# A change to a kernel

A Trainium2 kernel in raw Bass. Each change is traced through the code before it is run; then its result is given, and at the end why.

## The inputs

From the reference program:

~~~python
kernel_name = 'mk_decoder_preln_d2_seqx_r8_c05b1f'
~~~

The reference program's inputs, by name, type and shape:

~~~text
x: float32 [4, 256, 256]
ctx_512: float32 [4, 256, 64]
L0_attn_log_decay: float32 [16]
L0_attn_Wq: float32 [256, 256]
L0_attn_Wk: float32 [256, 256]
L0_attn_Wv: float32 [256, 256]
L0_attn_Wo: float32 [256, 256]
L0_attn_Wg1: float32 [256, 16]
L0_attn_Wg2: float32 [16, 256]
L0_attn_norm_w: float32 [256]
L0_xattn_W: float32 [1, 128]
L0_xattn_b: float32 [1]
L0_ffn_gate_w: float32 [16, 256]
L0_ffn_w1: float32 [16, 352, 256]
L0_ffn_w2: float32 [16, 256, 176]
L0_ffn_shared_w1: float32 [704, 256]
L0_ffn_shared_w2: float32 [256, 352]
L1_attn_wq: float32 [256, 256]
L1_attn_wk: float32 [256, 256]
L1_attn_wv: float32 [256, 256]
L1_attn_wo: float32 [256, 256]
L1_xattn_Wq: float32 [2048, 256]
L1_xattn_w_kc_q: float32 [16, 128, 192]
L1_xattn_w_kc_kv: float32 [16, 128, 64]
L1_xattn_W_qr: float32 [16, 192, 64]
L1_xattn_W_kr: float32 [16, 64, 64]
L1_xattn_Wo: float32 [256, 2048]
L1_ffn_gate_w: float32 [16, 256]
L1_ffn_w13: float32 [16, 352, 256]
L1_ffn_w2: float32 [16, 256, 176]
L1_ffn_sw13: float32 [704, 256]
L1_ffn_sw2: float32 [256, 352]
~~~

## The kernel

This version passes the check below. Parts that the changes do not touch are left out, as marked.

~~~python
from contextlib import ExitStack
import numpy as np
import concourse.bass as bass
from concourse import mybir
F32 = mybir.dt.float32
F32R = mybir.dt.float32r
BF16 = mybir.dt.bfloat16
ALU = mybir.AluOpType
ACT = mybir.ActivationFunctionType
AX = mybir.AxisListType.X
P = 128
D = 256
NB, SEQ = 4, 256
TILES = NB * SEQ // P
KD = D // P
HEADS, HD = 16, 16
EPS = 1e-5
NEG = -1e30
HALF = 512
E, TOP_K, INNER, SHARED = 16, 6, 176, 352
CHUNKS = -(-(E * INNER + SHARED) // P)
PACK = 4 * 128 + 256 + 128
RING = 5
XH, XK, XQ, XR, XC = 16, 128, 192, 64, 64
GROUPS = XH // 4
LO = XQ // 2
def pack_layout():
    at, n = {}, 0
    for name, width in (("wq", 4 * D), ("kcq", 4 * XQ), ("qrT", 2 * 4 * LO), ("krT", 4 * XC), ("kckv", 4 * XC), ("woT", 4 * D)):
        at[name] = (n, n + width)
        n += width
    return at, n
XP, XPACK = pack_layout()
def cx_layout():
    at, n = {}, 0
    for name, width in (("cosq", 3 * 2 * SEQ), ("sinq", 3 * 2 * SEQ), ("coskv", SEQ), ("sinkv", SEQ), ("gmask", 6)):
        at[name] = (n, n + width)
        n += width
    return at, n
CX, CX_W = cx_layout()
STAGES = 6
def const_layout():
    at, n = {}, 0
    for name, width in (("ident", 128), ("dist", SEQ), ("causal", SEQ), ("neg_qs", 128),
                        ("even", 1), ("odd", 1), ("even_s", 1), ("odd_s", 1), ("block_ones", 128), ("ones", 128),
                        ("cos", SEQ), ("sin", SEQ)):
        at[name] = (n, n + width)
        n += width
    return at, n
CONST, CONST_W = const_layout()
def build(nc, d, out, stages):
    with ExitStack() as ctx:
        def sb(name, shape, dt=F32, c=ctx):
            return c.enter_context(nc.sbuf_tensor(name, shape, dt))
        def sem(name):
            return ctx.enter_context(nc.semaphore(name))
        ps = ctx.enter_context(nc.psum_tensor("ps", [P, 8, 512], F32))
        X = sb("X", [P, TILES, D])
# ... lines 59 to 67 left out
        def k(name):
            a, b = CONST[name]
            return cst[:, a:b]
        ident = k("ident")
# ... lines 72 to 82 left out
        phase = ExitStack()
        with phase:
# ... lines 85 to 93 left out
            with ExitStack() as layer0:
                DT = sb("DT", [P, HEADS, SEQ], c=layer0)
# ... lines 96 to 110 left out
        phase = ExitStack()
        with phase:
            xTh = sb("xTh", [P, KD, 2, HALF], F32R, c=phase)
            xTl = sb("xTl", [P, KD, 2, HALF], F32R, c=phase)
            raw = sb("raw", [P, RING, PACK], c=phase)
            whi = sb("whi", [P, RING, PACK], F32R, c=phase)
            wlo = sb("wlo", [P, RING, PACK - 128], F32R, c=phase)
            sl = sb("sl", [P, 2, HALF], c=phase)
            h1 = sb("h1", [P, 2, HALF], c=phase)
            h2 = sb("h2", [P, 2, HALF], c=phase)
            ahi = sb("ahi", [P, 2, HALF], F32R, c=phase)
            alo = sb("alo", [P, 2, HALF], F32R, c=phase)
            CT = sb("CT", [64, 2, HALF], F32R, c=phase)
            gwr = sb("gwr", [P, KD, E], c=phase)
            gwh = sb("gwh", [P, KD, E], F32R, c=phase)
            gwl = sb("gwl", [P, KD, E], F32R, c=phase)
            lgT = sb("lgT", [E, 2, HALF], c=phase)
            nmx = sb("nmx", [P, TILES], c=phase)
            lgs = sb("lgs", [P, TILES, E], c=phase)
            ex = sb("ex", [P, TILES, E], c=phase)
            den = sb("den", [P, 2, TILES], c=phase)
            prob = sb("prob", [P, TILES, 18], c=phase)
            v8 = sb("v8", [P, TILES, 8], c=phase)
            left = sb("left", [P, TILES, 18], c=phase)
            comb = sb("comb", [P, TILES, 17], c=phase)
            zeros = sb("zeros", [P, HALF], F32R, c=phase)
            yS = sb("yS", [P, 2, 2, HALF], c=phase)
        phase = ExitStack()
        with phase:
            Aw = sb("Aw", [P, GROUPS, KD, 2, 4 * LO], c=phase)
            Gm = sb("Gm", [P, GROUPS, 2, 4, 128], c=phase)
            MM = sb("MM", [P, GROUPS, 2, D], c=phase)
# ... lines 143 to 159 left out
        def kx(name):
            a, b = CX[name]
            return cx[:, a:b]
# ... lines 163 to 189 left out
        f_pe_xt, f_hi, f_lo, f_lgT, f_lgTs, f_lg, f_d, f_ex, f_v, f_combT, f_cth, f_ctl = map(
            sem, ("f_pe_xt", "f_hi", "f_lo", "f_lgT", "f_lgTs", "f_lg", "f_d", "f_ex", "f_v", "f_combT", "f_cth", "f_ctl"))
        f_gw, f_gwh, f_gwl = map(sem, ("f_gw", "f_gwh", "f_gwl"))
        f_ones = sem("f_ones")
        raw_in = [[sem(f"raw_in{l}_{u}") for u in range(RING)] for l in range(2)]
        w_hi, w_lo = [[sem(f"{n}{l}") for l in range(2)] for n in ("w_hi", "w_lo")]
        s_g, s_u, s_c, s_silu, s_t2, s_t3, s_ahi, s_alo, s_y = [
            [sem(f"{n}{l}") for l in range(2)] for n in ("s_g", "s_u", "s_c", "s_silu", "s_t2", "s_t3", "s_ahi", "s_alo", "s_y")]
        f_ys, f_yt = sem("f_ys"), sem("f_yt")
        block = ctx.enter_context(nc.Block())
        N_FV = 24
        HALVES = 2 * NB
        SLOTS = 6
        FIRST = (4, 4)
        TURN = (4, 3)
        def score_bank(l, n):
            return FIRST[l] + n % TURN[l]
        def value_bank(l, b, m):
            return m if l else 2 * (b % 2) + m
        def norm_seq(n, b):
            return (b, NB + 2 * b, NB + 2 * b + 1)[n] if n < 3 else NB * n + b
        def out_bank(l, b):
            return 7 if l else 2 * (b % 2) + 1
        UNITS = NB * GROUPS
        def blocks(eng):
            with eng.Fori(0, CHUNKS // RING - 1) as i:
                yield i, False
            yield CHUNKS // RING - 1, True
        @block.sync
        def _(sp):
            xf = d["x"].rearrange("b n d -> (b n) d").rearrange("(t p) d -> p t d", p=P)
            for b in range(NB):
                sp.dma_start(X[:, 2 * b:2 * b + 2, :], xf[:, 2 * b:2 * b + 2, :]).then_inc(x_loaded[b], 16)
            sp.dma_start(xb_l[:, :, :], d["xb_l"]).then_inc(xb_loaded, 16)
            sp.dma_start(xb_r[:, :, :], d["xb_r"]).then_inc(xb_loaded, 16)
# ... lines 225 to 232 left out
            for l in range(2):
# ... lines 234 to 236 left out
                W = d[f"ffn{l}"]
# ... lines 238 to 241 left out
                with sp.Fori(0, CHUNKS // RING - 1) as i:
                    for u in range(RING):
                        c = i * RING + u
                        sp.wait_ge(w_lo[l], c + 1)
                        sp.dma_start(raw[:, u, :], W[bass.ds(c + RING, 1), :, :].rearrange("a p n -> p (a n)")).then_inc(raw_in[l][u], 16)
                if l == 0 and stages >= 5:
                    sp.wait_ge(x_done, 8 * 3)
# ... lines 249 to 262 left out
        def _(v):
            def norm(n, b):
                norm_statistics(n, b)
                normalise(n, b)
# ... lines 267 to 280 left out
            def normalise(n, b):
                two = slice(2 * b, 2 * b + 2)
                v.wait_ge(norm_sd, norm_seq(n, b) + 1)
                v.reciprocal(rstd[:, two], sd[:, two]).then_inc(norm_rstd, 1)
                v.wait_ge(norm_rstd, norm_seq(n, b) + 1)
                for t in (2 * b, 2 * b + 1):
                    v.tensor_scalar(xn[:, t, :], X[:, t, :], mv[:, t, 0:1], rstd[:, t:t + 1],
                                    ALU.subtract, ALU.mult).then_inc(norm_done, 1)
            def flat(x):
                return x.rearrange("p m s -> p (m s)")
            def project0(b):
                v.wait_ge(sig_done, 3 * b + 1)
                v.tensor_tensor(flat(qT[:, b]), ps[:, 0, :], sg[:, 0, :], ALU.mult).then_inc(q_ready, 1)
                v.wait_ge(sig_done, 3 * b + 2)
                v.scalar_tensor_tensor(flat(kE[:, b]), ps[:, 1, :], k("even"), sg[:, 1, :], ALU.mult, ALU.mult).then_inc(k_ready, 1)
                v.scalar_tensor_tensor(flat(kO[:, b]), ps[:, 1, :], k("odd"), sg[:, 1, :], ALU.mult, ALU.mult).then_inc(k_ready, 1)
                v.wait_ge(sig_done, 3 * b + 3)
                if b == 0:
                    v.wait_ge(pad_ready, 1)
                for st in range(2):
                    v.tensor_tensor(vpad[:, 2 * b + st, :, 0:HD], ps[:, 2, 256 * st:256 * st + 256].rearrange("p (h e) -> p h e", h=HEADS),
                                    sg[:, 2, 256 * st:256 * st + 256].rearrange("p (h e) -> p h e", h=HEADS), ALU.mult).then_inc(v_ready, 1)
            def project1(b):
                for j, tab in enumerate(("cos", "sin", "cos", "sin")):
                    v.wait_ge(pe_f, 4 * b + j + 1)
                    if b >= 1:
                        v.wait_ge(q_ready if j < 2 else k_sum, 4 + b if j < 2 else b)
                    v.tensor_tensor(sg[:, j, :].rearrange("p (m s) -> p m s", m=2), ps[:, j, :].rearrange("p (m s) -> p m s", m=2),
                                    k(tab).unsqueeze(1).to_broadcast([P, 2, SEQ]), ALU.mult).then_inc(rope_done, 1)
            def reciprocals(b):
                v.wait_ge(p_done, SLOTS * (HALVES + 2 * b + 2))
                v.reciprocal(prec_q[:, :], psum_q[:, b % 2, :]).then_inc(rec_ready, 1)
            def spread_reciprocals(b):
                v.wait_ge(rec_ready, 2 * NB + b + 1)
                if b >= 1:
                    v.wait_ge(pe_ss, HALVES + 2 * b)
                v.tensor_copy(prec_r[:, :, :], prec_q[:, :].unsqueeze(2).to_broadcast([P, 32, 32])).then_inc(spread_ready, 1)
            def scaled(l, b, m):
                if b >= 1:
                    v.wait_ge(pe_out, NB * l + b)
                if l == 0:
                    v.wait_ge(rec_ready, 2 * b + m + 1)
                    for e in range(2):
                        c = slice(256 * e, 256 * e + 256)
                        v.scalar_tensor_tensor(on[:, 2 * m + e, :], og[:, m, c], normw[:, 2 * m + e:2 * m + e + 1], rrec[:, m, c],
                                               ALU.mult, ALU.mult).then_inc(on_ready, 1)
                else:
                    v.wait_ge(pe_ss, HALVES + 2 * b + m + 1)
                    v.tensor_tensor(on[:, 2 * m:2 * m + 2, :].rearrange("p e q -> p (e q)"), og[:, m, :], ps[:, m, :], ALU.mult).then_inc(on_ready, 2)
            def add_out(l, b):
                v.wait_ge(pe_out, NB * l + b + 1)
                for t in range(2):
                    v.tensor_tensor(X[:, 2 * b + t, :], X[:, 2 * b + t, :], ps[:, out_bank(l, b), 256 * t:256 * t + 256], ALU.add).then_inc(
                        x_done if l else x_part, 1)
            def bilinear(b):
                if b == 0:
                    v.wait_ge(xsig_ready, NB)
                for t in (2 * b, 2 * b + 1):
                    v.scalar_tensor_tensor(X[:, t, :], xsig[:, t, :], 0.6, X[:, t, :], ALU.mult, ALU.add).then_inc(xb_part, 1)
                for t in (2 * b, 2 * b + 1):
                    v.wait_ge(xb_part, t + 1)
                    v.wait_ge(norm_done, 2 * norm_seq(1, b) + t % 2 + 1)
                    v.scalar_tensor_tensor(X[:, t, :], xn[:, t, :], 1.0 - 0.6, X[:, t, :], ALU.mult, ALU.add).then_inc(x_done, 2)
            def decayed(u, j):
                n = SLOTS * u + j
                v.wait_ge(pe_s, n + 1)
                bank = ps[:, score_bank(0, n), :]
                if j < 4:
                    h = 8 * (j // 2) + 2 * (2 * (u % 2) + j % 2)
                    v.tensor_tensor(P0[:, u % 2, j, :, :], bank.rearrange("p (e q) -> p e q", e=2), DT[:, h:h + 2, :], ALU.mult).then_inc(p_done, 1)
                else:
                    h = 2 * (2 * (u % 2) + j - 4)
                    v.tensor_tensor(P1[:, u % 2, j - 4::2, :, :], bank.rearrange("p (m e q) -> p m e q", m=2, e=2),
                                    DT[:, :, 0:128].rearrange("p (m h) q -> p m h q", m=2)[:, :, h:h + 2, :], ALU.mult).then_inc(p_done, 1)
            def row_max(u, j):
                n = SLOTS * u + j
                v.wait_ge(pe_s, SLOTS * HALVES + n + 1)
                bank = ps[:, score_bank(1, n), :]
                if j < 2:
                    v.tensor_reduce(nm[:, u % 2, 0, j::2, :], bank.rearrange("p (m e s) -> p m e s", m=2, e=2), AX, ALU.max, negate=True).then_inc(max_done, 1)
                else:
                    v.tensor_reduce(nm[:, u % 2, 1, j - 2, :], bank.rearrange("p (e s) -> p e s", e=2), AX, ALU.max, negate=True).then_inc(max_done, 1)
            def copy_transposed(u, g):
                n = 4 * u + g
                v.wait_ge(pe_ta, n + 1)
                v.tensor_copy(P0[:, u % 2, g, :, :].rearrange("p e q -> p (e q)"), ps[:, 2 + n % 2, :]).then_inc(ta_copied, 1)
# ... lines 367 to 424 left out
            def experts(l):
                for kk in range(KD):
                    for hf in range(2):
                        n = 2 * kk + hf
                        v.wait_ge(f_hi, 4 * l + n + 1)
                        v.tensor_tensor(xTl[:, kk, hf, :], ps[:, n, :], xTh[:, kk, hf, :].bitcast(F32), ALU.subtract).then_inc(f_lo, 1)
                v.wait_ge(f_gwh, l + 1)
                v.tensor_tensor(gwl[:, :, :], gwr[:, :, :], gwh[:, :, :].bitcast(F32), ALU.subtract).then_inc(f_gwl, 1)
                for c in range(2):
                    split_lo(l, c, c)
                v.wait_ge(f_lg, l + 1)
                lg = ps[:, 6, 0:TILES * E].rearrange("p (t e) -> p t e", t=TILES)
                v.tensor_reduce(nmx[:, :], lg, AX, ALU.max, negate=True).then_inc(f_v, 1)
                base = N_FV * l
                v.wait_ge(f_v, base + 1)
                v.tensor_tensor(lgs[:, :, :], lg, nmx[:, :].unsqueeze(2).to_broadcast([P, TILES, E]), ALU.add).then_inc(f_d, 1)
                v.wait_ge(f_ex, l + 1)
                v.tensor_reduce(den[:, 0, :], ex[:, :, :], AX, ALU.add).then_inc(f_v, 1)
                v.memset(prob[:, :, E:18], -1.0).then_inc(f_v, 1)
                v.memset(comb[:, :, E:17], 1.0).then_inc(f_v, 1)
                v.wait_ge(f_v, base + 4)
                v.reciprocal(den[:, 1, :], den[:, 0, :]).then_inc(f_v, 1)
                v.wait_ge(f_v, base + 5)
                v.tensor_tensor(prob[:, :, 0:E], ex[:, :, :], den[:, 1, :].unsqueeze(2).to_broadcast([P, TILES, E]), ALU.mult).then_inc(f_v, 1)
                v.wait_ge(f_v, base + 6)
                for t in range(TILES):
                    v.max(v8[:, t, :], prob[:, t, 0:E]).then_inc(f_v, 1)
                v.wait_ge(f_v, base + 14)
                v.memset(v8[:, :, TOP_K:8], -1.0).then_inc(f_v, 1)
                v.wait_ge(f_v, base + 15)
                for t in range(TILES):
                    v.match_replace(left[:, t, :], v8[:, t, :], prob[:, t, :], 0.0).then_inc(f_v, 1)
                v.wait_ge(f_v, base + 23)
                v.tensor_tensor(comb[:, :, 0:E], prob[:, :, 0:E], left[:, :, 0:E], ALU.subtract).then_inc(f_v, 1)
                v.wait_ge(f_v, base + 24)
                if l == 1:
                    v.tensor_reduce(den[:, 0, :], comb[:, :, 0:E], AX, ALU.add).then_inc(f_v, 1)
                    v.wait_ge(f_v, base + 25)
                    v.tensor_scalar(den[:, 0, :], den[:, 0, :], 1e-20, None, ALU.add).then_inc(f_v, 1)
                    v.wait_ge(f_v, base + 26)
                    v.reciprocal(den[:, 1, :], den[:, 0, :]).then_inc(f_v, 1)
                    v.wait_ge(f_v, base + 27)
                    v.tensor_tensor(comb[:, :, 0:E], comb[:, :, 0:E], den[:, 1, :].unsqueeze(2).to_broadcast([P, TILES, E]), ALU.mult).then_inc(f_v, 1)
                for hf in range(2):
                    v.wait_ge(f_cth, 2 * l + hf + 1)
                    v.tensor_tensor(CT[32:49, hf, :], ps[0:17, 6 + hf, :], CT[0:17, hf, :].bitcast(F32), ALU.subtract).then_inc(f_ctl, 1)
                for i, last in blocks(v):
                    for u in range(2 * RING):
                        n = i * (2 * RING) + u
                        c = i * RING + u // 2
                        v.wait_ge(s_silu[l], n + 1)
                        v.wait_ge(s_u[l], n + 1)
                        v.tensor_tensor(h1[:, u % 2, :], ps[:, 5, :], sl[:, u % 2, :], ALU.mult).then_inc(s_t2[l], 1)
                        v.wait_ge(s_c[l], n + 1)
                        v.wait_ge(s_t2[l], n + 1)
                        v.tensor_tensor(h2[:, u % 2, :], ps[:, 6, :], h1[:, u % 2, :], ALU.mult).then_inc(s_t3[l], 1)
                        v.wait_ge(s_ahi[l], n + 1)
                        v.tensor_tensor(alo[:, u % 2, :], h2[:, u % 2, :], ahi[:, u % 2, :].bitcast(F32), ALU.subtract).then_inc(s_alo[l], 1)
                        if u % 2 == 0 and not (last and u // 2 + 2 >= RING):
                            split_lo(l, c + 2, (u // 2 + 2) % RING)
                for t in range(TILES):
                    v.wait_ge(f_yt, 4 * l + t // 2 + 1)
                    v.tensor_tensor(X[:, t, :], X[:, t, :], ps[:, 7 - t // 2, 256 * (t % 2):256 * (t % 2) + 256], ALU.add).then_inc(x_done, 1)
                    if l == 0 and t % 2:
                        norm_statistics(3, t // 2)
                    if l == 0 and t % 2 and t > 2:
                        normalise(3, t // 2 - 1)
                if l == 0:
                    normalise(3, NB - 1)
            def split_lo(l, c, slot):
                v.wait_ge(w_hi[l], c + 1)
                v.tensor_tensor(wlo[:, slot, :], raw[:, slot, 0:PACK - 128], whi[:, slot, 0:PACK - 128].bitcast(F32), ALU.subtract).then_inc(w_lo[l], 1)
            def cross():
                v.wait_ge(x_done, 8 * 4)
# ... lines 499 to 519 left out
                def rope(w, j):
                    n = 3 * w + j
                    v.wait_ge(x_q, n + 1)
                    if w >= 1:
                        v.wait_ge(x_qr, 2 * (n - 3) + 2)
                    v.tensor_tensor(r1[:, j, :], ps[:, n % 2, :], kx("cosq")[:, 512 * j:512 * j + 512], ALU.mult).then_inc(x_r, 1)
                    v.tensor_tensor(r2[:, j, :], ps[:, n % 2, :], kx("sinq")[:, 512 * j:512 * j + 512], ALU.mult).then_inc(x_r, 1)
                def row_max(w, n):
                    v.wait_ge(x_m, 4 * w + n + 1)
                    v.tensor_reduce(nmq[:, n // 2, n % 2, 0:2], ps[:, 3 + n % 2, :].rearrange("p (e s) -> p e s", e=2),
                                    AX, ALU.max, negate=True).then_inc(x_max, 1)
                def reciprocals(w):
                    v.wait_ge(x_p, 4 * w + 4)
                    v.reciprocal(rsum[:, :, :, :], sums[:, :, :, :]).then_inc(x_rec, 1)
                    v.wait_ge(x_rec, w + 1)
                    if w >= 1:
                        v.wait_ge(x_rt, w)
                    for st in range(2):
                        v.tensor_copy(rsumr[:, st, :, :, :], rsum[:, st, :, :].rearrange("p a e -> p e a").unsqueeze(3).to_broadcast([P, 2, 2, 64])).then_inc(x_rs, 1)
                def copy_transposed(w, k):
                    v.wait_ge(x_pt, 4 * w + k + 1)
                    v.tensor_copy(Px[:, k // 2, k % 2, :], ps[:, 5, :]).then_inc(x_ptv, 1)
                def contexts(w):
                    v.wait_ge(x_c, w + 1)
                    v.wait_ge(x_rcopied, w + 1)
                    if w >= 1:
                        v.wait_ge(x_o, w)
                    v.tensor_tensor(ctxS[:, :, :].rearrange("p e s -> p (e s)"), ps[:, 6, :], recx[:, :], ALU.mult).then_inc(x_ctx, 1)
                def add_output(b):
                    v.wait_ge(x_o, GROUPS * (b + 1))
                    for t in range(2):
                        v.tensor_tensor(X[:, 2 * b + t, :], X[:, 2 * b + t, :], ps[:, 7, 256 * t:256 * t + 256], ALU.add).then_inc(x_done, 1)
                    norm_statistics(5, b)
# ... lines 553 to 594 left out
        def _(a):
            def norm(n, b):
                if n == 0 and b == 0:
                    a.wait_ge(eps_ready, 1)
                a.wait_ge(norm_var, 2 * norm_seq(n, b) + 2)
                a.activation(sd[:, 2 * b:2 * b + 2], mv[:, 2 * b:2 * b + 2, 1], ACT.Sqrt, bias=epsc[:, 0:1]).then_inc(norm_sd, 1)
            def decay(heads):
                for h in heads:
                    a.activation(DT[:, h, :], k("dist"), ACT.Exp, scale=ld_bc[:, h:h + 1]).then_inc(dt_exp, 1)
            def transposed_tokens(i, b):
                a.wait_ge(pe_xt, i + 1)
                a.activation(xT4[:, :, b, :], ps[:, 7, :].rearrange("p (k s) -> p k s", k=KD), ACT.Copy).then_inc(xt_ready, 1)
            def attention0():
                transposed_tokens(0, 0)
                for b in range(NB):
# ... lines 610 to 619 left out
                    a.wait_ge(pe_g1, b + 1)
                    a.activation(g1S[:, b, :], ps[0:HD, 3, 0:SEQ], ACT.Copy).then_inc(g1_ready, 1)
                    if b < 2:
                        decay(range(8 * b, 8 * b + 8))
# ... lines 624 to 638 left out
            def gate(b):
                a.wait_ge(pe_gate, b + 1)
                a.activation(sgate[:, b, :, :], ps[:, 5:7, :], ACT.Sigmoid).then_inc(gate_ready, 1)
            def attention1():
                transposed_tokens(NB, 0)
                for b in range(NB):
# ... lines 645 to 649 left out
                    for st in range(2):
                        a.activation(vpad[:, 2 * b + st, :, 0:HD], ps[:, 6, 256 * st:256 * st + 256].rearrange("p (h e) -> p h e", h=HEADS),
                                     ACT.Copy).then_inc(v_ready, 1)
                for u in range(HALVES + 3):
                    for j in range(SLOTS):
                        if u < HALVES:
                            probabilities(u, j)
                        if j == 0 and 3 <= u <= HALVES + 1 and u % 2:
                            for m in range(2):
                                a.wait_ge(pe_o, HALVES + u - 1)
                                a.activation(og[:, m, :], ps[:, value_bank(1, 0, m), :], ACT.Copy).then_inc(og_ready, 1)
                        if j in (1, 3) and 1 <= u <= HALVES:
                            n = 2 * (u - 1) + j // 2
                            a.wait_ge(pe_tb, n + 1)
                            g = 2 * (j // 2)
                            a.activation(P1[:, (u - 1) % 2, g:g + 2, :, :].rearrange("p g e q -> p (g e q)"), ps[:, 7, :], ACT.Copy).then_inc(tb_copied, 1)
                        if u >= 4 and (u % 2, j) == (0, 1):
                            norm(4, u // 2 - 2)
# ... lines 668 to 681 left out
            def split_hi(l, c, slot, turn):
                a.wait_ge(raw_in[l][slot], 16 * (turn + 1))
                a.activation(whi[:, slot, :], raw[:, slot, :], ACT.Copy).then_inc(w_hi[l], 1)
            def experts(l):
                for kk in range(KD):
                    for hf in range(2):
                        n = 2 * kk + hf
                        a.wait_ge(f_pe_xt, 4 * l + n + 1)
                        a.activation(xTh[:, kk, hf, :], ps[:, n, :], ACT.Copy).then_inc(f_hi, 1)
                a.wait_ge(f_gw, 16 * (l + 1))
                a.activation(gwh[:, :, :], gwr[:, :, :], ACT.Copy).then_inc(f_gwh, 1)
                for c in range(2):
                    split_hi(l, c, c, 0)
                for hf in range(2):
                    a.wait_ge(f_lgT, 2 * l + hf + 1)
                    a.activation(lgT[:, hf, :], ps[0:E, 4 + hf, :], ACT.Copy).then_inc(f_lgTs, 1)
                a.wait_ge(f_d, l + 1)
                a.activation(ex[:, :, :], lgs[:, :, :], ACT.Exp).then_inc(f_ex, 1)
                for hf in range(2):
                    a.wait_ge(f_combT, 2 * l + hf + 1)
                    a.wait_ge(f_ones, 2 * (l + 1))
                    a.activation(CT[0:17, hf, :], ps[0:17, 6 + hf, :], ACT.Copy).then_inc(f_cth, 1)
                for i, last in blocks(a):
                    for u in range(2 * RING):
                        n = i * (2 * RING) + u
                        c = i * RING + u // 2
                        a.wait_ge(s_g[l], n + 1)
                        a.activation(sl[:, u % 2, :], ps[:, 4, :], ACT.Silu).then_inc(s_silu[l], 1)
                        a.wait_ge(s_t3[l], n + 1)
                        a.activation(ahi[:, u % 2, :], h2[:, u % 2, :], ACT.Copy).then_inc(s_ahi[l], 1)
                        if u % 2 == 0 and not (last and u // 2 + 2 >= RING):
                            split_hi(l, c + 2, (u // 2 + 2) % RING, i + (u // 2 + 2) // RING)
                for mt in range(2):
                    for hf in range(2):
                        a.wait_ge(s_y[l], 2 * CHUNKS + 1)
                        a.activation(yS[:, mt, hf, :], ps[:, 2 * mt + hf, :], ACT.Copy).then_inc(f_ys, 1)
                if l == 0:
                    for b in range(NB):
                        norm(3, b)
            def cross():
                a.wait_ge(x_done, 8 * 4)
                for hg in range(GROUPS):
                    for jj in range(4):
                        a.wait_ge(x_pea, 4 * hg + jj + 1)
                        a.activation(Aw[:, hg, :, :, LO * jj:LO * jj + LO], ps[:, jj, 0:2 * XQ].rearrange("p (k h f) -> p k h f", k=KD, h=2),
                                     ACT.Copy).then_inc(x_a, 1)
                    a.wait_ge(x_pem, hg + 1)
                    a.activation(MM[:, hg, :, :].rearrange("p e n -> p (e n)"), ps[:, 6, :], ACT.Copy).then_inc(x_mm, 1)
                    a.wait_ge(pe_xt, 8 + hg + 1)
                    a.activation(xT4[:, :, hg, :], ps[:, 7, :].rearrange("p (k s) -> p k s", k=KD), ACT.Copy).then_inc(xt_ready, 1)
                for w in range(UNITS):
                    a.wait_ge(x_t, w + 1)
                    a.activation(tS[:, :, :].rearrange("p e s -> p (e s)"), ps[:, 2, :], ACT.Copy).then_inc(x_ts, 1)
                    for n in range(4):
                        a.wait_ge(x_max, 4 * w + n + 1)
# ... lines 737 to 742 left out
                    for k in (0, 2):
                        a.wait_ge(x_pt, 4 * w + k + 1)
                        a.activation(Px[:, k // 2, k % 2, :], ps[:, 5, :], ACT.Copy).then_inc(x_pta, 1)
                    a.wait_ge(x_rt, w + 1)
                    if w >= 1:
                        a.wait_ge(x_ctx, w)
                    a.activation(recx[:, :], ps[:, 2, :], ACT.Copy).then_inc(x_rcopied, 1)
                    if w % GROUPS == 0 and w:
                        norm(5, w // GROUPS - 1)
# ... lines 752 to 770 left out
        def _(g):
            g.dma_start(ld_bc[:, :], d["ld"]).then_inc(ld_loaded, 16)
            g.memset(vpad[:, :, :, :], 0.0).then_inc(pad_ready, 1)
            g.wait_ge(dt_exp, HEADS)
            g.tensor_tensor(DT[:, :, :], DT[:, :, :], k("causal").unsqueeze(1).to_broadcast([P, HEADS, SEQ]), ALU.mult).then_inc(dt_ready, 1)
            def zero_fill(l):
                g.wait_ge(x_done, 8 * (2 + 3 * l))
                g.memset(CT[:, :, :].bitcast(F32), 0.0).then_inc(f_ones, 1)
                g.memset(zeros[:, :].bitcast(F32), 0.0).then_inc(f_ones, 1)
            if stages >= 3:
                zero_fill(0)
            if stages >= 4:
                g.wait_ge(x_done, 8 * 3)
                g.memset(vpad[:, :, :, :], 0.0).then_inc(pad_ready, 1)
                for b in range(NB):
                    g.wait_ge(rope_done, 4 * b + 2)
                    g.tensor_tensor(qT[:, b].rearrange("p m s -> p (m s)"), sg[:, 0, :], sg[:, 1, :], ALU.add).then_inc(q_ready, 1)
                    g.wait_ge(rope_done, 4 * b + 4)
                    if b >= 1:
# ... lines 790 to 806 left out
        def _(pe):
            def mm(o, l, r, start, stop):
                return pe.matmul(o, l, r, start=start, stop=stop, skip_group_check=True)
            def transposed_tokens(l, b):
                i = NB * l + b
                pe.wait_ge(norm_done, 8 * 3 * l + 2 * b + 2)
                if b >= 1:
                    pe.wait_ge(xt_ready, i)
                for kk in range(KD):
                    for t in range(2):
                        last = pe.transpose(ps[:, 7, 256 * kk + 128 * t:256 * kk + 128 * t + 128], xn[:, 2 * b + t, 128 * kk:128 * kk + 128], ident)
                last.then_inc(pe_xt, 1)
            def features(l, bank, j, b):
                w = (wqkv0, wqkv1)[l]
                for m in range(2):
                    for kk in range(KD):
                        last = mm(ps[:, bank, 256 * m:256 * m + 256], w[:, j, kk, 128 * m:128 * m + 128], xT4[:, kk, b, :], kk == 0, kk == KD - 1)
                return last
            def tokens(l, bank, j, b):
                w = (wqkv0, wqkv1)[l]
                for st in range(2):
                    for kk in range(KD):
                        last = mm(ps[:, bank, 256 * st:256 * st + 256], xT4[:, kk, b, 128 * st:128 * st + 128], w[:, j, kk, :], kk == 0, kk == KD - 1)
                return last
            def gate(b):
                pe.wait_ge(g1_ready, b + 1)
                if b >= 1:
                    pe.wait_ge(gate_ready, b)
                for grp in range(4):
                    last = mm(ps[:, 5 + grp // 2, 256 * (grp % 2):256 * (grp % 2) + 256], wg2[:, grp, :], g1S[:, b, :], True, True)
                last.then_inc(pe_gate, 1)
            def mixed_values(l, u):
                b = u // 2
                for st in range(2):
                    for m in range(2):
                        for e in range(2):
                            for gi in range(2):
                                g = 2 * (u % 2) + gi
                                last = mm(ps[32 * g:32 * g + 32, value_bank(l, b, m), 256 * e + 128 * st:256 * e + 256], vpad[:, 2 * b + st, 8 * m + 2 * g + e, :],
                                          (P0 if st == 0 else P1)[:, u % 2, 2 * m + gi, e, :], st == 0 and e == 0, st == 1)
                last.then_inc(pe_o, 1)
            def output(l, b):
                pe.wait_ge(on_ready, 4 * (NB * l + b) + 4)
                for t in range(2):
                    for grp in range(4):
                        last = mm(ps[:, out_bank(l, b), 256 * t:256 * t + 256], on[:, grp, 128 * t:128 * t + 128], wo_gap[:, l, grp, :], grp == 0, grp == 3)
                last.then_inc(pe_out, 1)
# ... lines 854 to 887 left out
            def transpose_a(u, g):
                n, par = 4 * u + g, u % 2
                pe.wait_ge(p_done, SLOTS * (HALVES + u) + 3 + g)
                if n >= 2:
                    pe.wait_ge(ta_copied, n - 1)
                for e in range(2):
                    pe.transpose(ps[:, 2 + n % 2, 256 * e:256 * e + 128], Q0[:, par, g, e, :], ident)
                    last = pe.transpose(ps[:, 2 + n % 2, 256 * e + 128:256 * e + 256], Q1[:, par, g, e, 0:128], ident)
                last.then_inc(pe_ta, 1)
            def transpose_b(u, half):
                n, par = 2 * u + half, u % 2
                if n >= 1:
                    pe.wait_ge(tb_copied, n)
                if half == 0 and u >= 3 and u % 2:
                    pe.wait_ge(x_done, 8 * 3 + 2 * ((u - 3) // 2) + 2)
                for c in range(4):
                    last = pe.transpose(ps[:, 7, 128 * c:128 * c + 128], Q1[:, par, 2 * half + c // 2, c % 2, 128:256], ident)
                last.then_inc(pe_tb, 1)
            def attention0():
# ... lines 907 to 934 left out
                for u in range(HALVES + 2):
                    for j in range(SLOTS):
# ... lines 937 to 955 left out
                        if b >= 0 and (u % 2, j) == (0, 4):
                            for m in range(2):
                                pe.wait_ge(sq_ready, 2 * b + m + 1)
                                mm(ps[:, value_bank(0, b, m), :], k("block_ones"), sq[:, m, :], True, True).then_inc(pe_ss, 1)
                        if b >= 0 and (u % 2, j) == (1, 4):
                            output(0, b)
# ... lines 962 to 1015 left out
            def experts(l):
                stage = 2 + 3 * l
                for kk in range(KD):
                    for hf in range(2):
                        for t in range(4):
                            pe.wait_ge(norm_done, 2 * norm_seq(stage, 2 * hf + t // 2) + t % 2 + 1)
                            last = pe.transpose(ps[:, 2 * kk + hf, 128 * t:128 * t + 128], xn[:, 4 * hf + t, 128 * kk:128 * kk + 128], ident)
                        last.then_inc(f_pe_xt, 1)
                pe.wait_ge(f_lo, 4 * (l + 1))
                pe.wait_ge(f_gwl, l + 1)
                for hf in range(2):
                    pairs = ((gwh, xTh), (gwl, xTh), (gwh, xTl))
                    for j, (w, x) in enumerate(pairs):
                        for kk in range(KD):
                            last = mm(ps[0:E, 4 + hf, :], w[:, kk, :], x[:, kk, hf, :], j + kk == 0, j == 2 and kk == 1)
                    last.then_inc(f_lgT, 1)
                pe.wait_ge(f_lgTs, 2 * (l + 1))
                for t in range(TILES):
                    last = pe.transpose(ps[:, 6, E * t:E * t + E], lgT[:, t // 4, 128 * (t % 4):128 * (t % 4) + 128], ident[0:E, 0:E])
                last.then_inc(f_lg, 1)
                pe.wait_ge(f_ones, 2 * (l + 1))
                for bank in range(4):
                    last = mm(ps[:, bank, :], zeros[:, 0:128], zeros[:, :], True, False)
                last.then_inc(s_y[l], 1)
                def gate_up(n, u):
                    slot, hf = u // 2 % RING, u % 2
                    pe.wait_ge(w_lo[l], nchunk(n, u) + 1)
                    pe.wait_ge(s_silu[l], n)
                    three(4, whi, wlo, slot, 0, hf).then_inc(s_g[l], 1)
                    pe.wait_ge(s_t2[l], n)
                    three(5, whi, wlo, slot, 256, hf).then_inc(s_u[l], 1)
                def three(bank, hi, lo, slot, col, hf):
                    first = True
                    for w, x in ((hi, xTh), (lo, xTh), (hi, xTl)):
                        for kk in range(KD):
                            last = mm(ps[:, bank, :], w[:, slot, col + 128 * kk:col + 128 * kk + 128], x[:, kk, hf, :], first, False)
                            first = False
                    return last
                def weights_of_experts(n, u):
                    pe.wait_ge(s_t3[l], n)
                    mm(ps[:, 6, :], whi[0:64, u // 2 % RING, PACK - 128:PACK], CT[:, u % 2, :], True, True).then_inc(s_c[l], 1)
                def down(n, u):
                    slot, hf = u // 2 % RING, u % 2
                    pe.wait_ge(s_alo[l], n + 1)
                    for mt in range(2):
                        for w, x in ((whi, ahi), (wlo, ahi), (whi, alo)):
                            last = mm(ps[:, 2 * mt + hf, :], w[:, slot, 512 + 128 * mt:640 + 128 * mt], x[:, u % 2, :], False, False)
                    last.then_inc(s_y[l], 1)
                def nchunk(n, u):
                    return cur[0] * RING + u // 2
                cur = [0]
                gate_up(0, 0)
                for t in range(TILES):
                    if t == 0:
                        pe.wait_ge(f_v, 24 if l == 0 else 24 + 28)
                    last = pe.transpose(ps[0:17, 6 + t // 4, 128 * (t % 4):128 * (t % 4) + 128], comb[:, t, :], ident)
                    if t % 4 == 3:
                        last.then_inc(f_combT, 1)
                pe.wait_ge(f_ctl, 2 * (l + 1))
                weights_of_experts(0, 0)
                for i, last in blocks(pe):
                    cur[0] = i
                    for u in range(2 * RING):
                        n = i * (2 * RING) + u
                        if not (last and u == 2 * RING - 1):
                            gate_up(n + 1, u + 1)
                            weights_of_experts(n + 1, u + 1)
                        down(n, u)
                pe.wait_ge(f_ys, 4 * (l + 1))
                for t in range(TILES):
                    for mt in range(2):
                        last = pe.transpose(ps[:, 7 - t // 2, 256 * (t % 2) + 128 * mt:256 * (t % 2) + 128 * mt + 128],
                                            yS[:, mt, t // 4, 128 * (t % 4):128 * (t % 4) + 128], ident)
                    if t % 2:
                        last.then_inc(f_yt, 1)
            def cross():
                def part_of(slot, name, rows=P):
                    a, b = XP[name]
                    return wx[0:rows, slot, a:b]
                pe.wait_ge(on_ready, 8 * NB)
                for hg in range(GROUPS):
# ... lines 1097 to 1121 left out
                    b = hg
                    pe.wait_ge(*((xt_ready, 8 + b) if b else (x_done, 8 * 4)))
                    pe.wait_ge(norm_done, 8 * 4 + 2 * b + 2)
                    for kk in range(KD):
# ... lines 1126 to 1136 left out
                def latent_queries(w, j):
                    b, hg, n = w // GROUPS, w % GROUPS, 3 * w + j
                    if n >= 2:
                        pe.wait_ge(x_r, 2 * (n - 2) + 2)
                    for part in range(2):
                        for kk in range(KD):
                            last = mm(ps[:, n % 2, 256 * part:256 * part + 256], Aw[:, hg, kk, part, 128 * j:128 * j + 128], xT4[:, kk, b, :], kk == 0, kk == 1)
                    last.then_inc(x_q, 1)
                def query_side(w):
                    pe.wait_ge(x_qr, 6 * w + 6)
                    if w >= 1:
                        pe.wait_ge(x_rcopied, w)
                    for pair in range(2):
                        n = 0
                        for piece in (2 * pair, 2 * pair + 1):
                            j = pair + piece % 2
                            for part in range(2):
                                last = mm(ps[:, 2, 256 * pair:256 * pair + 256], Gm[:, w % GROUPS, part, piece, :], qr[:, j, part, :], n == 0, n == 3)
                                n += 1
                    last.then_inc(x_t, 1)
                def max_scores(w, n):
                    st, ab = n // 2, n % 2
                    r = slice(64 * ab, 64 * ab + 64)
                    if n == 0:
                        pe.wait_ge(x_ts, w + 1)
                    if 4 * w + n >= 2:
                        pe.wait_ge(x_p, 4 * w + n - 1)
                    for pair in range(2):
                        last = mm(ps[:, 3 + ab, 256 * pair:256 * pair + 256], tS[r, pair, 128 * st:128 * st + 128], kvT[r, w // GROUPS, :], True, True)
                    last.then_inc(x_m, 1)
# ... lines 1167 to 1180 left out
                def transposed_reciprocals(w):
                    pe.wait_ge(x_rs, 2 * w + 2)
                    for pair in range(2):
                        for st in range(2):
                            last = pe.transpose(ps[:, 2, 256 * pair + 128 * st:256 * pair + 128 * st + 128], rsumr[:, st, pair, :, :].rearrange("p a c -> p (a c)"), ident)
                    last.then_inc(x_rt, 1)
                def weighted_contexts(w, k):
                    ab, lt = k // 2, k % 2
                    if k == 0 and w >= 1:
                        pe.wait_ge(x_ctx, w)
                    if lt:
                        pe.wait_ge(x_ptv, 2 * w + ab + 1)
                    else:
                        pe.wait_ge(x_pta, 2 * w + ab + 1)
                    last = mm(ps[:, 6, :], kvaug[:, 2 * (w // GROUPS) + lt, ab, :], Px[:, ab, lt, :], k == 0, k == 3)
                    if k == 3:
                        last.then_inc(x_c, 1)
                def output(w):
                    b, hg = w // GROUPS, w % GROUPS
                    pe.wait_ge(x_ctx, w + 1)
                    if w == 0:
                        pe.wait_ge(x_kvt, 2)
                    elif hg == 0:
                        pe.wait_ge(x_done, 8 * 4 + 2 * b)
                    for t in range(2):
                        for pair in range(2):
                            last = mm(ps[:, 7, 256 * t:256 * t + 256], ctxS[:, pair, 128 * t:128 * t + 128], MM[:, hg, pair, :],
                                      hg + t + pair == 0, hg == 3 and pair == 1)
                    last.then_inc(x_o, 1)
# ... lines 1210 to 1248 left out
    def put(name, a):
        lo, hi = CONST[name]
        c[:, lo:hi] = np.asarray(a, np.float32).reshape(P, hi - lo)
# ... lines 1252 to 1274 left out
    def put(name, a):
        lo, hi = CX[name]
        c[:, lo:hi] = np.asarray(a, np.float32).reshape(P, hi - lo)
    def angles(dim, feature):
        inv = np.float32(1.0) / np.float32(10000.0) ** (np.arange(0, dim, 2, dtype=np.float32) / np.float32(dim))
        return (pos * inv[feature // 2][..., None]).astype(np.float32)
# ... lines 1281 to 1292 left out
    def put(name, a):
        lo, hi = XP[name]
        o[:, 0:a.shape[1], lo:hi] = a.reshape(GROUPS, a.shape[1], hi - lo)
    def by_group(a, *axes):
        return a.reshape((GROUPS, 4) + a.shape[1:]).transpose(axes)
# ... lines 1298 to 1304 left out
def rows_to_lhs(w):
    return w.reshape(KD, P, -1).transpose(1, 0, 2)
def gap_rows(w):
    n = w.shape[1]
    o = np.zeros((4, 32, 4, n), w.dtype)
    w = w.reshape(2, 4, 2, HD, n)
    for m in range(2):
        for e in range(2):
            o[:, 0:HD, 2 * m + e] = w[m, :, e]
    return o.reshape(P, 4, n)
def expert_pack(w13, w2, s13, s2):
    total = CHUNKS * P
    flat = E * INNER
    def rows(experts, shared):
        o = np.zeros((total, D), np.float32)
        o[:flat] = experts.reshape(flat, D)
        o[flat:flat + SHARED] = shared
        return o
    g = rows(w13[:, :INNER], s13[:SHARED]).reshape(CHUNKS, P, KD, P)
    u = rows(w13[:, INNER:], s13[SHARED:]).reshape(CHUNKS, P, KD, P)
    dn = rows(w2.transpose(0, 2, 1), s2.T).reshape(CHUNKS, P, D)
    sel = np.zeros((total, P), np.float32)
    r = np.arange(total)
    e = np.where(r < flat, r // INNER, E)
    sel[r, e] = 1
    sel[r, 32 + e] = 1
    sel = sel.reshape(CHUNKS, P, P).transpose(0, 2, 1)
    g = g.transpose(0, 3, 2, 1).reshape(CHUNKS, P, 2 * P)
    u = u.transpose(0, 3, 2, 1).reshape(CHUNKS, P, 2 * P)
    return np.concatenate([g, u, dn, sel], axis=2)
def lay_out(i):
    i = {k: np.asarray(v) for k, v in i.items()}
    ctxT = i["ctx_512"].transpose(2, 0, 1)
# ... lines 1338 to 1363 left out
def kernel(**inputs):
# ... lines 1365 to 1370 left out
    for name, a in lay_out(inputs).items():
        a = _np.ascontiguousarray(a)
        arrays[f"in_{name}"] = a
        aps[name] = nc.dram_tensor(f"in_{name}", a.shape, _mybir.dt.from_np(a.dtype), kind="ExternalInput").ap()
    out = nc.dram_tensor("out", (NB, SEQ, D), F32, kind="ExternalOutput").ap()
# ... lines 1376 to 1379 left out
~~~

## The check

Each version is built for the chip and then run in the instruction-level simulator with its race detector on. The run must end, and the outputs must be finite and agree with the reference within bounds. A version can fail by a data race, a semaphore race, a deadlock, NaN or inf, wrong values, a read of memory that it has not written, or a refusal by the build. The simulator fills memory that was never written with NaN and refuses most reads of bytes that still belong to an earlier tile.

## Change 1, to the kernel above

~~~diff
--- before.py
+++ after.py
@@ -19,6 +19,7 @@
 HALF = 512
 E, TOP_K, INNER, SHARED = 16, 6, 176, 352
 CHUNKS = -(-(E * INNER + SHARED) // P)
+SHARED_CHUNKS = SHARED // P
 PACK = 4 * 128 + 256 + 128
 RING = 5
 XH, XK, XQ, XR, XC = 16, 128, 192, 64, 64
@@ -121,6 +122,7 @@
             ahi = sb("ahi", [P, 2, HALF], F32R, c=phase)
             alo = sb("alo", [P, 2, HALF], F32R, c=phase)
             CT = sb("CT", [64, 2, HALF], F32R, c=phase)
+            halves = sb("halves", [64, HALF], F32R, c=phase)
             gwr = sb("gwr", [P, KD, E], c=phase)
             gwh = sb("gwh", [P, KD, E], F32R, c=phase)
             gwl = sb("gwl", [P, KD, E], F32R, c=phase)
@@ -212,7 +214,8 @@
             return 7 if l else 2 * (b % 2) + 1
         UNITS = NB * GROUPS
         def blocks(eng):
-            with eng.Fori(0, CHUNKS // RING - 1) as i:
+            yield 0, False
+            with eng.Fori(1, CHUNKS // RING - 1) as i:
                 yield i, False
             yield CHUNKS // RING - 1, True
         @block.sync
@@ -465,9 +468,6 @@
                     v.reciprocal(den[:, 1, :], den[:, 0, :]).then_inc(f_v, 1)
                     v.wait_ge(f_v, base + 27)
                     v.tensor_tensor(comb[:, :, 0:E], comb[:, :, 0:E], den[:, 1, :].unsqueeze(2).to_broadcast([P, TILES, E]), ALU.mult).then_inc(f_v, 1)
-                for hf in range(2):
-                    v.wait_ge(f_cth, 2 * l + hf + 1)
-                    v.tensor_tensor(CT[32:49, hf, :], ps[0:17, 6 + hf, :], CT[0:17, hf, :].bitcast(F32), ALU.subtract).then_inc(f_ctl, 1)
                 for i, last in blocks(v):
                     for u in range(2 * RING):
                         n = i * (2 * RING) + u
@@ -480,6 +480,9 @@
                         v.tensor_tensor(h2[:, u % 2, :], ps[:, 6, :], h1[:, u % 2, :], ALU.mult).then_inc(s_t3[l], 1)
                         v.wait_ge(s_ahi[l], n + 1)
                         v.tensor_tensor(alo[:, u % 2, :], h2[:, u % 2, :], ahi[:, u % 2, :].bitcast(F32), ALU.subtract).then_inc(s_alo[l], 1)
+                        if isinstance(n, int) and n < 2:
+                            v.wait_ge(f_cth, 2 * l + n + 1)
+                            v.tensor_tensor(CT[32:49, n, :], ps[0:17, 7, :], CT[0:17, n, :].bitcast(F32), ALU.subtract).then_inc(f_ctl, 1)
                         if u % 2 == 0 and not (last and u // 2 + 2 >= RING):
                             split_lo(l, c + 2, (u // 2 + 2) % RING)
                 for t in range(TILES):
@@ -697,10 +700,6 @@
                     a.activation(lgT[:, hf, :], ps[0:E, 4 + hf, :], ACT.Copy).then_inc(f_lgTs, 1)
                 a.wait_ge(f_d, l + 1)
                 a.activation(ex[:, :, :], lgs[:, :, :], ACT.Exp).then_inc(f_ex, 1)
-                for hf in range(2):
-                    a.wait_ge(f_combT, 2 * l + hf + 1)
-                    a.wait_ge(f_ones, 2 * (l + 1))
-                    a.activation(CT[0:17, hf, :], ps[0:17, 6 + hf, :], ACT.Copy).then_inc(f_cth, 1)
                 for i, last in blocks(a):
                     for u in range(2 * RING):
                         n = i * (2 * RING) + u
@@ -709,6 +708,10 @@
                         a.activation(sl[:, u % 2, :], ps[:, 4, :], ACT.Silu).then_inc(s_silu[l], 1)
                         a.wait_ge(s_t3[l], n + 1)
                         a.activation(ahi[:, u % 2, :], h2[:, u % 2, :], ACT.Copy).then_inc(s_ahi[l], 1)
+                        if isinstance(n, int) and n < 2:
+                            a.wait_ge(f_combT, 2 * l + n + 1)
+                            a.wait_ge(f_ones, 3 * (l + 1))
+                            a.activation(CT[0:17, n, :], ps[0:17, 7, :], ACT.Copy).then_inc(f_cth, 1)
                         if u % 2 == 0 and not (last and u // 2 + 2 >= RING):
                             split_hi(l, c + 2, (u // 2 + 2) % RING, i + (u // 2 + 2) // RING)
                 for mt in range(2):
@@ -777,6 +780,7 @@
                 g.wait_ge(x_done, 8 * (2 + 3 * l))
                 g.memset(CT[:, :, :].bitcast(F32), 0.0).then_inc(f_ones, 1)
                 g.memset(zeros[:, :].bitcast(F32), 0.0).then_inc(f_ones, 1)
+                g.memset(halves[:, :].bitcast(F32), 0.5).then_inc(f_ones, 1)
             if stages >= 3:
                 zero_fill(0)
             if stages >= 4:
@@ -1033,16 +1037,26 @@
                 for t in range(TILES):
                     last = pe.transpose(ps[:, 6, E * t:E * t + E], lgT[:, t // 4, 128 * (t % 4):128 * (t % 4) + 128], ident[0:E, 0:E])
                 last.then_inc(f_lg, 1)
-                pe.wait_ge(f_ones, 2 * (l + 1))
+                pe.wait_ge(f_ones, 3 * (l + 1))
                 for bank in range(4):
                     last = mm(ps[:, bank, :], zeros[:, 0:128], zeros[:, :], True, False)
                 last.then_inc(s_y[l], 1)
+                def after(semaphore, n):
+                    if not isinstance(n, int) or n > 0:
+                        pe.wait_ge(semaphore, n)
+                def combine_transposed(hf):
+                    pe.wait_ge(f_v, 24 if l == 0 else 24 + 28)
+                    if hf:
+                        pe.wait_ge(f_ctl, 2 * l + 1)
+                    for t in range(4):
+                        last = pe.transpose(ps[0:17, 7, 128 * t:128 * t + 128], comb[:, 4 * hf + t, :], ident)
+                    last.then_inc(f_combT, 1)
                 def gate_up(n, u):
                     slot, hf = u // 2 % RING, u % 2
                     pe.wait_ge(w_lo[l], nchunk(n, u) + 1)
-                    pe.wait_ge(s_silu[l], n)
+                    after(s_silu[l], n)
                     three(4, whi, wlo, slot, 0, hf).then_inc(s_g[l], 1)
-                    pe.wait_ge(s_t2[l], n)
+                    after(s_t2[l], n)
                     three(5, whi, wlo, slot, 256, hf).then_inc(s_u[l], 1)
                 def three(bank, hi, lo, slot, col, hf):
                     first = True
@@ -1052,8 +1066,11 @@
                             first = False
                     return last
                 def weights_of_experts(n, u):
-                    pe.wait_ge(s_t3[l], n)
-                    mm(ps[:, 6, :], whi[0:64, u // 2 % RING, PACK - 128:PACK], CT[:, u % 2, :], True, True).then_inc(s_c[l], 1)
+                    after(s_t3[l], n)
+                    if isinstance(n, int) and n == 2 * SHARED_CHUNKS:
+                        pe.wait_ge(f_ctl, 2 * (l + 1))
+                    share = halves[:, :] if isinstance(n, int) and n < 2 * SHARED_CHUNKS else CT[:, u % 2, :]
+                    mm(ps[:, 6, :], whi[0:64, u // 2 % RING, PACK - 128:PACK], share, True, True).then_inc(s_c[l], 1)
                 def down(n, u):
                     slot, hf = u // 2 % RING, u % 2
                     pe.wait_ge(s_alo[l], n + 1)
@@ -1065,13 +1082,6 @@
                     return cur[0] * RING + u // 2
                 cur = [0]
                 gate_up(0, 0)
-                for t in range(TILES):
-                    if t == 0:
-                        pe.wait_ge(f_v, 24 if l == 0 else 24 + 28)
-                    last = pe.transpose(ps[0:17, 6 + t // 4, 128 * (t % 4):128 * (t % 4) + 128], comb[:, t, :], ident)
-                    if t % 4 == 3:
-                        last.then_inc(f_combT, 1)
-                pe.wait_ge(f_ctl, 2 * (l + 1))
                 weights_of_experts(0, 0)
                 for i, last in blocks(pe):
                     cur[0] = i
@@ -1080,6 +1090,8 @@
                         if not (last and u == 2 * RING - 1):
                             gate_up(n + 1, u + 1)
                             weights_of_experts(n + 1, u + 1)
+                        if isinstance(n, int) and n < 2:
+                            combine_transposed(n)
                         down(n, u)
                 pe.wait_ge(f_ys, 4 * (l + 1))
                 for t in range(TILES):
@@ -1314,18 +1326,17 @@
     return o.reshape(P, 4, n)
 def expert_pack(w13, w2, s13, s2):
     total = CHUNKS * P
-    flat = E * INNER
     def rows(experts, shared):
         o = np.zeros((total, D), np.float32)
-        o[:flat] = experts.reshape(flat, D)
-        o[flat:flat + SHARED] = shared
+        o[:SHARED] = shared
+        o[SHARED:SHARED + E * INNER] = experts.reshape(E * INNER, D)
         return o
     g = rows(w13[:, :INNER], s13[:SHARED]).reshape(CHUNKS, P, KD, P)
     u = rows(w13[:, INNER:], s13[SHARED:]).reshape(CHUNKS, P, KD, P)
     dn = rows(w2.transpose(0, 2, 1), s2.T).reshape(CHUNKS, P, D)
     sel = np.zeros((total, P), np.float32)
     r = np.arange(total)
-    e = np.where(r < flat, r // INNER, E)
+    e = np.where(r < SHARED, E, np.minimum((r - SHARED) // INNER, E))
     sel[r, e] = 1
     sel[r, 32 + e] = 1
     sel = sel.reshape(CHUNKS, P, P).transpose(0, 2, 1)
~~~

### Trace

1. The hunks, in order.
   - `SHARED_CHUNKS = 352 // 128 = 2`.
   - New SBUF buffer `halves` [64, 512] F32R.
   - `blocks` peels trip 0; the loop becomes `Fori(1, 4)`.
   - Vector: the two `CT[32:49]` subtractions move into the loop at n = 0, 1 and read bank 7.
   - Scalar: the two `CT[0:17]` copies move likewise, with `f_ones` count 3(l+1).
   - GpSimd: a third memset per layer, `halves` = 0.5.
   - PE: `f_ones` count 3(l+1); new `after` and `combine_transposed` (bank 7); `weights_of_experts` uses `halves` for n < 4 and waits on `f_ctl` at n = 4; the transposes of `comb` and two waits leave the place before `weights_of_experts(0, 0)`; `combine_transposed(n)` is called at n = 0, 1.
   - Host: `expert_pack` puts the shared rows first and rebuilds `sel`.

2. Trip counts. CHUNKS = ceil(3168/128) = 25, so CHUNKS // RING = 5. The old trips were 0..3 in the loop and 4 last. The new trips are 0 as an int, 1..3 in the loop, and 4 last. Each engine still runs 50 units. In trip 4, n = 40..49, so no `n < 2` or `n == 4` branch fires there. The SP refill loop is untouched and counts `w_lo` the same way. The counts agree.

3. Does `halves` give weight 1 to the shared rows? Rows 0..351 have e = 16, so `sel[r,16]` and `sel[r,48]` are 1, both inside `whi[0:64]`. The matmul sums 0.5 + 0.5 = 1. Units n = 0..3 are chunks 0 and 1, rows 0..255, all shared. Chunk 2 is mixed and uses `CT`. Rows 352 + 176k map to expert k; the padding rows at 3168 and above get E with zero weights. The host layout is consistent.

4. Is `halves` written before its first read? `g.memset(halves...)` is the third increment of `f_ones`, and PE runs `pe.wait_ge(f_ones, 3 * (l + 1))` before the zero matmuls, ahead of every `weights_of_experts`. In layer 1 the counts go from 3 to 6. GpSimd writes only SBUF here. That closes.

5. Does the moved handshake deadlock? PE at u = 0 runs `gate_up(1, 1)` (needs `s_silu` 1, `s_t2` 1), then weights for n = 1 (`s_t3` 1), then `combine_transposed(0)` (`f_v` 24, or 52 in layer 1, which Vector reaches before its loop), then `down(0)` (`s_alo` 1). Scalar at n = 0 does silu, `ahi`, then waits `f_combT` 2l+1. Vector does `alo`, then waits `f_cth` 2l+1, then gives `f_ctl` 2l+1. At u = 1 PE's `combine_transposed(1)` waits `f_ctl` 2l+1, which depends only on work already issued. At n = 4 `f_ctl` 2(l+1) needs the n = 1 pieces, issued at u = 1. `gate_up(4, 4)` needs `w_lo` 3, from `split_lo(2)`, after Vector's n = 0 piece. No cycle appears.

6. Bank 7. The second transposed half overwrites the first only after `f_ctl` 2l+1, and Vector's subtraction follows Scalar's copy through `f_cth`. Both reads of half 0 are therefore finished.

7. The removed block. With the transposes of `comb` went two PE waits that stood before `weights_of_experts(0, 0)`: `pe.wait_ge(f_v, 24 ...)` and `pe.wait_ge(f_ctl, 2 * (l + 1))`. The matmul that followed writes the whole of bank 6: `mm(ps[:, 6, :], ..., True, True)`. Who else holds bank 6 at that moment?

8. Bank 6 carries the router logits. PE transposes `lgT` into `ps[:, 6, E * t:E * t + E]`, columns 0..127, and increments `f_lg`. Vector then waits `f_lg` l+1 and reads `lg = ps[:, 6, 0:TILES * E]` twice: the `tensor_reduce` into `nmx` (incrementing `f_v`) and the `tensor_tensor` into `lgs` (incrementing `f_d`). The second read waits on the first through `f_v` base+1.

9. Is anything between `f_lg` and the n = 0 weights matmul ordered after those reads? PE's path, line by line:
   - `pe.wait_ge(f_ones, 3 * (l + 1))`: GpSimd memsets, started by `x_done`, independent of the logits.
   - Four zero matmuls on banks 0..3: no further wait.
   - `gate_up(0, 0)`: `pe.wait_ge(w_lo[l], 0 + 1)`. That increment comes from `split_lo(l, 0, 0)`, which Vector issues in `for c in range(2)` before `v.wait_ge(f_lg, l + 1)`. It says nothing about the reads.
   - `after(s_silu[l], 0)` and `after(s_t2[l], 0)`: skipped; a count of 0 would be no order either.
   - `weights_of_experts(0, 0)`: `after(s_t3[l], 0)` is skipped, `n == 4` is false, and the operand is `halves`. The matmul issues.
   So `f_v` and `f_d` are not waited on by PE before it writes bank 6.

10. Could Scalar order it indirectly? Scalar waits `f_d` before `Exp`, and only then takes silu at n = 0. PE first waits on `s_silu` in `gate_up(1, 1)`, which comes after the n = 0 weights matmul. That order arrives too late. In the earlier version `f_v` 24 closed this, since Vector's chain to 24 passes both `lg` reads.

11. Consequence. PE's write of `ps[:, 6, 0:512]` and Vector's reads of `ps[:, 6, 0:128]` touch the same bytes, the same bank and all four quadrants, and nothing orders them. The Trainium skill says that TensorE writing and VectorE reading one bank and quadrant together is a `PSUM_COLLISION`, and that PSUM must be guarded by semaphore per bank and quadrant. Twelve `gate_up` matmuls of 512 columns stand in between, so Vector may usually be done in time, but duration is not an order. The same gap exists in layer 1.

12. Remaining places. For n = 1 the `s_t3` wait of 1 puts the write after Vector's n = 0 product, which follows the `lg` reads in its waits, so only n = 0 is open. Banks 4 and 5 are covered by `f_lgTs`. `CT` rows 17..31 and 49..63 remain zero from the memset counted in `f_ones`. The `CT[32:49]` subtraction starts at partition 32, with one SBUF and one PSUM input, as in its former form.

13. Weighing. The arithmetic, the handshake and bank 7 hold. The one fault is the lost order between Vector's `lg` reads and the first bank 6 weights matmul, present on every schedule as an unordered pair and met at layer 0, unit 0. A race detector is forecast to report it before any output is compared.

Verdict before the run: it fails with a data race (chance of passing: 4 in 100).

### Result

The version failed with a data race.

~~~text
PsumBankConflict: PSUM bank conflict (core 0): DVE READ(ps) and the earlier PE WRITE(ps) both use PSUM bank 6, partitions 0-31, and nothing orders them: the earlier instruction is PE instruction #445 and engine DVE is only synchronized with PE instructions through #428.
Prior Instruction I-4468 :  PE Matmult out=[dt.float32@ps_set+3072:[[4096, 128], [1, 512]]] in=[dt.float32r@halves_set:[[512, 64], [1, 512]], dt.float32r@whi_set+768:[[4480, 64], [1, 128]]] start_tensor_calc=True stop_tensor_calc=True tile_size=(64, 128) tile_position=(0, 0)  update:S[s_c0]++1
Current Instruction I-619 : DVE TensorReduce wait:S[f_lg]>=1 out=[dt.float32@nmx_set:[[8, 128], [1, 8]]] in=[dt.float32@ps_set+3072:[[4096, 128], [16, 8], [1, 16]]] op=AluOpType.max axis=AxisListType.X negate=True  update:S[f_v]++1
~~~

## Trying a fix

Steps 7 to 11 found it: PE #445 is the unit 0 `halves` matmul into bank 6, and I-619 is the logits reduce into `nmx`. PE must wait for both reads. `f_d` at `l + 1` supplies this, since the second read waits on the first through `f_v`.

~~~diff
--- before.py
+++ after.py
@@ -1083,4 +1083,5 @@
                 cur = [0]
                 gate_up(0, 0)
+                pe.wait_ge(f_d, l + 1)
                 weights_of_experts(0, 0)
                 for i, last in blocks(pe):
~~~

Vector raises `f_d` once a layer, on the second logits read, so the wait puts the bank 6 write after both reads in each layer. Vector needs only `f_lg` to get there, which PE has already raised, so no cycle arises; the next `f_d` increment follows a later `f_lg`. Bank 7, `CT` and `halves` keep their printed orders. The remaining risk is a second fault in the peeled trip or in a left-out line, and it looks small. Chance of passing: 93 in 100.

The patched version passed the check.

The pass confirms that the wait on `f_d` removes the race and, with both layers run, that no further fault was reported; the patched version was not run on a chip. It cures the fault and keeps the change: top-k selection may still overlap the unit 0 weights matmul and the unit 1 gate matmuls, while Vector's own work on the units stays behind its top-k work in program order. It gives up the overlap of the first weights matmul with the two logits reads. The forecast's "needs only `f_lg`" is false: Vector also passes `w_hi` 2 (layer's own semaphore) in `split_lo(l, 1, 1)` and `f_v` base + 1, neither of which needs later PE work.

## Why change 1 failed

The deciding rule comes from the message and the Trainium skill's PSUM page: two engines that use one bank and quadrant need an order between them. Before the change, `pe.wait_ge(f_v, 24 ...)` gave it, since Vector's `f_v` increments reach 24 (52 in layer 1) only after both `lg` reads.

A chip would be exposed too: by the same page an overlap raises `PSUM_COLLISION` and returns wrong data, and an early write would overwrite the logits. Not run on a chip.

The trace in hindsight. Steps 7 to 10 decided it, and they hold. The guess in step 11 that Vector "may usually be done in time" gets no support: the message lists the PE write as the earlier access. The failing run shows the bank 6 write unordered with the first logits read in layer 0; the second read follows from the code. The layer 1 gap named in step 11 was not shown by that run; the patched version closes it as well, since the wait on `f_d` counts to `l + 1`. The trace named no second fault, and the run of the patched version showed none.

To carry over. When a change moves a block that held waits, list for each PSUM bank or buffer used after its old place which accesses by other engines those waits had ordered, not only the data the block itself produced. Here the wait for `comb` had also guarded the logits in bank 6.
